# A change to a kernel

A Trainium2 kernel in Tile. Each change is traced through the code before it is run; then its result is given, and at the end why.

## The inputs

From the reference program:

~~~python
kernel_name = 'mk_xattn_ffn_d2_seqx_r4_8f97bb'
~~~

The reference program's inputs, by name, type and shape:

~~~text
x: float32 [32, 128, 256]
ctx_1024: float32 [32, 128, 256]
itok_BxS2_0_31: int32 [32, 128]
mask_BxS2_ff1: float32 [32, 128]
L0_xattn_Wq: float32 [256, 256]
L0_xattn_bq: float32 [256]
L0_xattn_Wk: float32 [256, 256]
L0_xattn_bk: float32 [256]
L0_xattn_Wv: float32 [256, 256]
L0_xattn_bv: float32 [256]
L0_xattn_Wo: float32 [256, 256]
L0_xattn_bo: float32 [256]
L0_ffn_router_w: float32 [8, 256]
L0_ffn_w1: float32 [8, 1024, 256]
L0_ffn_w2: float32 [8, 256, 1024]
L0_ffn_expert_scale: float32 [8]
L1_xattn_Wq_c: float32 [256, 256]
L1_xattn_bq_c: float32 [256]
L1_xattn_Wk_s: float32 [256, 256]
L1_xattn_bk_s: float32 [256]
L1_xattn_Wv_s: float32 [256, 256]
L1_xattn_bv_s: float32 [256]
L1_xattn_Wq_s: float32 [256, 256]
L1_xattn_bq_s: float32 [256]
L1_xattn_Wk_c: float32 [256, 256]
L1_xattn_bk_c: float32 [256]
L1_xattn_Wv_c: float32 [256, 256]
L1_xattn_bv_c: float32 [256]
L1_xattn_Wg: float32 [256, 512]
L1_xattn_bg: float32 [256]
L1_ffn_Wg: float32 [256, 8]
L1_ffn_bg: float32 [8]
L1_ffn_W1: float32 [8, 256, 1024]
L1_ffn_W2: float32 [8, 256, 1024]
L1_ffn_W3: float32 [8, 1024, 256]
~~~

## The kernel

This version passes the check below. Parts that the changes do not touch are left out, as marked.

~~~python
from contextlib import ExitStack
import concourse.bass as bass
import concourse.tile as tile
from concourse import mybir
from concourse.bass import IndirectOffsetOnAxis
from concourse.bass_types import dram_disjoint_views
from concourse.masks import make_identity
from concourse._compat import with_exitstack
F32 = mybir.dt.float32
F16 = mybir.dt.float16
BF16 = mybir.dt.bfloat16
I32 = mybir.dt.int32
# ... lines 13 to 16 left out
PSUM = bass.MemoryType.PSUM
DRAM = bass.MemoryType.DRAM
B, S, D = 32, 128, 256
T = B * S
NT = T // 128
G = 4
NG = NT // G
GT = G * 128
H, HD = 16, 16
# ... lines 26 to 46 left out
):
    nc = tc.nc
    V, A, P, Q, TE = nc.vector, nc.scalar, nc.gpsimd, nc.sync, nc.tensor
    const = ctx.enter_context(tc.tile_pool(name="const", bufs=1))
    dram = ctx.enter_context(tc.tile_pool(name="dram", bufs=1, space=DRAM))
    small = ctx.enter_context(tc.tile_pool(name="small", bufs=3))
    id32 = const.tile([128, 128], F32, name="id32")
# ... lines 54 to 56 left out
    ones16 = const.tile([128, 128], F16, name="ones16")
# ... lines 58 to 64 left out
    P.iota(iota8i, [[1, 8]], base=0, channel_multiplier=0)
# ... lines 66 to 68 left out
    P.iota(tokid, [[128, NT]], base=0, channel_multiplier=1)
    dumpid = const.tile([128, 1], I32, name="dumpid")
    P.iota(dumpid, [[0, 1]], base=DUMP, channel_multiplier=1)
# ... lines 72 to 81 left out
    P.iota(bi, [[1, NBLK]], base=0, channel_multiplier=0)
# ... lines 83 to 95 left out
        Q.dma_start(out=acc[T:T + 128, :], in_=pad[:, 0:D])
# ... lines 97 to 110 left out
    def split(ps, hi, lo, scale=None, bias=None):
        if bias is not None:
            A.activation(hi, ps, AF.Identity, bias=bias)
            V.scalar_tensor_tensor(lo, ps, bias, hi, ALU.add, ALU.subtract)
        elif scale is not None:
            A.activation(hi, ps, AF.Copy, scale=float(scale))
            V.scalar_tensor_tensor(lo, ps, float(scale), hi, ALU.mult, ALU.subtract)
        else:
            A.copy(hi, ps)
            V.tensor_tensor(lo, ps, hi, ALU.subtract)
    def mm3(ps, lhs, rhs, nk, first=True, last=True):
# ... lines 122 to 129 left out
    def load_w(pool, src, shape, scale, name, stp, stag="wstage", bufs=1):
        st = stp.tile([128] + shape, F32, name="wstage", tag=stag)
        Q.dma_start(out=st, in_=src)
# ... lines 133 to 135 left out
    def col(pool, src, name, n=2, scale=None):
        t = pool.tile([128, n], F32, name=name, bufs=1)
        Q.dma_start(out=t, in_=src)
        if scale is not None:
            V.tensor_scalar(t, t, float(scale), None, ALU.mult)
        return t
    def row(pool, src, name):
        n = src.shape[-1]
        t = pool.tile([128, n], F32, name=name, bufs=1)
        Q.dma_start(out=t, in_=src.to_broadcast([128, n]))
        return t
    psb = ctx.enter_context(tc.tile_pool(name="psb", bufs=2, space=PSUM))
    psm = ctx.enter_context(tc.tile_pool(name="psm", bufs=3, space=PSUM))
    psa = ctx.enter_context(tc.tile_pool(name="psa", bufs=1, space=PSUM))
    def interleave(*parts):
        order = sorted(
            ((i + 0.5) / len(p), n, i) for n, p in enumerate(parts) for i in range(len(p))
        )
        for _, n, i in order:
            parts[n][i]()
# ... lines 156 to 160 left out
    def timeline(items):
        for t, n, f in sorted((t, n, f) for n, (t, f) in enumerate(items)):
            k0 = len(nc.cur_bb.bb.instructions)
            f()
            if HOOK is not None:
                HOOK.append((t, n, [i.name for i in nc.cur_bb.bb.instructions[k0:]], f))
    def layernorm(pool, x4, name, act, keep=None):
# ... lines 168 to 175 left out
        P.tensor_tensor(rs, rs, nhalf, ALU.pow)
        if keep is not None:
            keep["mean"] = mv[:, :, 0]
            keep["sd"] = small.tile([128, G], F32, name="sd")
            V.scalar_tensor_tensor(keep["sd"], mv[:, :, 1], EPS, rs, ALU.add, ALU.mult)
        xn = pool.tile([128, G, D], F32, name=name, bufs=1)
        if act:
            nm = small.tile([128, G], F32, name="nmr")
            V.scalar_tensor_tensor(nm, mv[:, :, 0], -1.0, rs, ALU.mult, ALU.mult)
        for j in range(G):
            if act:
                A.activation(
                    xn[:, j, :], x4[:, j, :], AF.Identity, bias=nm[:, j:j + 1], scale=rs[:, j:j + 1]
                )
            else:
                V.tensor_scalar(
                    xn[:, j, :], x4[:, j, :], mv[:, j, 0:1], rs[:, j:j + 1],
                    ALU.subtract, ALU.mult,
                )
        return xn
    def layernorm_act(pool, x4, sums, name):
        mn = small.tile([128, G], F32, name="lnm")
        nm = small.tile([128, G], F32, name="lnb")
        V.tensor_scalar(mn, sums, -1.0 / D, None, ALU.mult)
        xn = pool.tile([128, G, D], F32, name=name, bufs=1)
        ss = small.tile([128, G], F32, name="lnss")
        for j in range(G):
            A.activation(
                xn[:, j, :], x4[:, j, :], AF.Square, bias=mn[:, j:j + 1],
                accum_out=ss[:, j:j + 1],
            )
        V.tensor_scalar(ss, ss, 1.0 / D, EPS, ALU.mult, ALU.add)
        P.tensor_tensor(ss, ss, nhalf, ALU.pow)
        V.tensor_tensor(nm, mn, ss, ALU.mult)
        for j in range(G):
            A.activation(
                xn[:, j, :], x4[:, j, :], AF.Identity, bias=nm[:, j:j + 1], scale=ss[:, j:j + 1]
            )
        return xn, mn, ss
    def transpose_split(xn, dst, c):
        ps = psm.tile([128, GT], F32, name="mm")
        for j in range(G):
            TE.transpose(ps[:, j * 128:(j + 1) * 128], xn[:, j, c * 128:(c + 1) * 128], id32)
        split(ps, dst[:, 0, c, :], dst[:, 1, c, :])
    def dispatch_chunks(pool, get_x, get_sum, g, logit, cum, views, base, prob, ext, nrows):
        st = {}
        def norm():
            st["xn"], st["mean"], st["rs"] = layernorm_act(pool, get_x(), get_sum(), "xnr")
        def payload():
            xn = st["xn"]
            pay = pool.tile([128, G, ROW], F32, name="pay")
            p16 = pay[:, :, 0:D].bitcast(F16)
            A.copy(p16[:, :, 0:D], xn)
            P.tensor_tensor(p16[:, :, D:2 * D], xn, p16[:, :, 0:D], ALU.subtract)
            P.tensor_copy(pay[:, :, 259:260].bitcast(I32), tokid[:, g * G:(g + 1) * G, None])
            st["pay"] = pay
            if not prob:
                st["xT"] = pool.tile([128, G, 4, 128], F16, name="payT", bufs=1)
        def transp(j2):
            p16 = st["pay"][:, :, 0:D].bitcast(F16)
            ps = psm.tile([128, 2, 4, 128], F16, name="mm")
            for j in range(2):
                for q in range(4):
                    TE.transpose(ps[:, j, q, :], p16[:, j2 * 2 + j, q * 128:(q + 1) * 128], id16)
            A.copy(st["xT"][:, j2 * 2:j2 * 2 + 2], ps)
        def logits():
            val = small.tile([128, G, 8], F32, name="val")
            logit(st, val)
            if prob:
                mx = small.tile([128, G], F32, name="rmx")
                V.tensor_reduce(mx, val, AX.X, ALU.max)
                V.tensor_tensor(val, val, mx[:, :, None].to_broadcast([128, G, 8]), ALU.subtract)
                A.activation(val, val, AF.Exp)
                V.tensor_reduce(mx, val, AX.X, ALU.add)
                V.reciprocal(mx, mx)
                V.tensor_tensor(val, val, mx[:, :, None].to_broadcast([128, G, 8]), ALU.mult)
            v8 = small.tile([128, G, 8], F32, name="v8")
            i8 = small.tile([128, G, 8], U32, name="i8")
            for j in range(G):
                V.max(v8[:, j, :], val[:, j, :])
                V.max_index(i8[:, j, :], v8[:, j, :], val[:, j, :])
# ... lines 257 to 259 left out
            V.tensor_tensor(
                oh, iota8[:, None, None, :].to_broadcast([128, G, 2, 8]),
                top[:, :, :, None].to_broadcast([128, G, 2, 8]), ALU.is_equal,
            )
            m = small.tile([128, G, 8], F16, name="msel")
            V.tensor_tensor(m, oh[:, :, 0, :], oh[:, :, 1, :], ALU.add)
            mc = small.tile([128, G + 1, 8], F16, name="mcum")
            V.tensor_copy(mc[:, 0, :], cum)
            for j in range(G):
                V.tensor_tensor(mc[:, j + 1, :], mc[:, j, :], m[:, j, :], ALU.add)
            V.tensor_copy(cum, mc[:, G, :])
            st.update(v8=v8, top=top, oh=oh, m=m, mc=mc)
        def weights():
            dv = small.tile([128, G], F32, name="dv")
            V.tensor_tensor(dv, st["v8"][:, :, 0], st["v8"][:, :, 1], ALU.subtract)
            A.activation(dv, dv, AF.Tanh, scale=0.5)
            wf = st["pay"][:, :, 256:259]
            ws = 0.5 / 64.0 / 128.0
            V.tensor_scalar(wf[:, :, 0], dv, ws, ws, ALU.mult, ALU.add)
            V.tensor_scalar(wf[:, :, 1], dv, -ws, ws, ALU.mult, ALU.add)
            V.tensor_copy(wf[:, :, 2], st["top"][:, :, 0])
            if prob:
                sel2 = small.tile([128, G, 2, 8], F32, name="sel2")
                V.tensor_tensor(
                    sel2, st["oh"], ext[:, None, None, :].to_broadcast([128, G, 2, 8]), ALU.mult
                )
                es = small.tile([128, G, 2], F32, name="essel")
                V.tensor_reduce(es, sel2, AX.X, ALU.add)
                V.tensor_tensor(wf[:, :, 0:2], wf[:, :, 0:2], es, ALU.mult)
        def rank():
            oh, m, mc = st["oh"], st["m"], st["mc"]
            rk = psm.tile([128, G, 8], F32, name="mm")
            TE.matmul(rk, tri, m, start=True, stop=False)
            TE.matmul(rk, ones16, mc[:, 0:G, :], start=False, stop=True)
            gp = small.tile([128, G, 8], F32, name="gpos")
            V.tensor_tensor(gp, rk, base[:, None, :].to_broadcast([128, G, 8]), ALU.add)
            if not prob:
                ov = small.tile([128, G, 8], F32, name="over")
                V.tensor_scalar(ov, rk, CAP - 0.5, BIG, ALU.is_ge, ALU.mult)
                V.tensor_tensor(gp, gp, ov, ALU.add)
            sel = small.tile([128, G, 2, 8], F32, name="selp")
            V.tensor_tensor(sel, oh, gp[:, :, None, :].to_broadcast([128, G, 2, 8]), ALU.mult)
            posf = small.tile([128, G, 2], F32, name="posf")
            V.tensor_reduce(posf, sel, AX.X, ALU.add)
            pos = small.tile([128, G, 2], I32, name="posi")
            V.tensor_copy(pos, posf)
            st["pos"] = pos
        def scatter(j, k):
            with behind(mybir.EngineType.Pool):
                P.indirect_dma_start(
                    out=views[(g * G + j) * 2 + k],
                    out_offset=IndirectOffsetOnAxis(ap=st["pos"][:, j, k:k + 1], axis=0),
                    in_=st["pay"][:, j, :], in_offset=None,
                    bounds_check=nrows - 1, oob_is_err=False,
                )
        ch = [(0.0, norm), (0.12, payload), (0.38, logits), (0.47, rank), (0.5, weights)]
        if not prob:
            ch += [(0.24, lambda: transp(0)), (0.28, lambda: transp(1))]
        return ch + [(0.62 + 0.1 * n, lambda n=n: scatter(n // 2, n % 2)) for n in range(2 * G)]
    cum2 = const.tile([128, 8], F16, name="cum2")
    P.memset(cum2, 0.0)
    cum4 = const.tile([128, 8], F16, name="cum4")
    P.memset(cum4, 0.0)
    rw = const.tile([128, 2, 2, 8], F16, name="rw")
    gw = const.tile([128, 2, 2, 8], F16, name="gw")
    for src, dst in ((rwT, rw), (gwT, gw)):
        st = small.tile([128, 2, 8], F32, name="rwst")
        Q.dma_start(out=st, in_=src)
        split(st, dst[:, 0], dst[:, 1], scale=64.0)
    es_b = row(const, escale, "es_b")
    gb_b = row(const, gb, "gb_b")
    def stage1(drain):
        with ExitStack() as c1:
            pd = c1.enter_context(tc.tile_pool(name="s1d", bufs=2, side="right", reuse_waits="tile"))
            pb = c1.enter_context(tc.tile_pool(name="s1b", bufs=2, side="right", reuse_waits="tile"))
            pp = pb
            ca = c1.enter_context(ExitStack())
            pa = ca.enter_context(tc.tile_pool(name="s1a", bufs=2, reuse_waits="tile"))
            d1 = c1.enter_context(tc.tile_pool(name="s1dr", bufs=2, space=DRAM))
            NS = 3
            wq = load_w(pa, wqT, [2, D], 2.0, "wq", pp, "p32")
            wkk = load_w(pa, wkT, [2, D], 2.0, "wk", pp, "p32")
            wv = load_w(pa, wvT, [2, D], 16.0, "wv", pp, "p32")
            wo = load_w(pd, woT, [2, D], 16.0, "wo", pp, "p32")
            bqc = col(pa, bq, "bqc", scale=2.0)
            bkc = col(pa, bk, "bkc", scale=2.0)
            bvc = col(pd, bv, "bvc", scale=16.0)
# ... lines 347 to 349 left out
            split(bo1, bo16[:, 0], bo16[:, 1], scale=256.0)
            rwo = pd.tile([128, 2, 2, 8], F16, name="rwo", bufs=1)
            won = load_w(pb, wo_n, [2, D], 16.0, "nv", pp, "p32", bufs=NS)
            rps = psm.tile([128, 2, 8], F32, name="mm")
# ... lines 354 to 358 left out
            split(rps, rwo[:, 0], rwo[:, 1], scale=1.0 / 16.0)
            boc = col(pd, bo_c, "boc")
            rw32 = pd.tile([128, 2, 2, 8], F32, name="rw32", bufs=1)
            Q.dma_start(out=rw32[:, :, 0, :], in_=rwT)
            V.tensor_tensor(
                rw32[:, :, 1, :], rw32[:, :, 0, :], boc[:, :, None].to_broadcast([128, 2, 8]), ALU.mult
            )
            one32 = pd.tile([128, 128], F32, name="one32", bufs=1)
            P.memset(one32, 1.0)
            rsp = psm.tile([128, 2, 8], F32, name="mm")
            for c in range(2):
                TE.matmul(rsp, one32, rw32[:, c], start=c == 0, stop=c == 1)
# ... lines 371 to 384 left out
            V.tensor_reduce(fn, sq.rearrange("p k t -> p t k"), AX.X, ALU.add)
# ... lines 386 to 392 left out
            tp = psb.tile([128, 5, 128], F16, name="big")
            for k in range(5):
                TE.transpose(tp[:, k, :], ax[:, 4 * k:4 * k + 4, :], id16)
# ... lines 396 to 402 left out
            V.tensor_scalar(mrow, mrow, -1.0, 1.0, ALU.mult, ALU.add)
# ... lines 404 to 406 left out
            V.tensor_tensor(mh[:, 1], mrow, mh[:, 0], ALU.subtract)
# ... lines 408 to 411 left out
            qa = [pb.tile([128, 8, GT], F16, name=f"qa{i}", bufs=1) for i in range(NS)]
            ka = [pb.tile([128, 8, GT], F16, name=f"ka{i}", bufs=1) for i in range(NS)]
            cr = pb.tile([3, GT], F16, name="crow", bufs=1)
            P.memset(cr, 16.0)
            P.memset(cr[0:1, :], -32768.0)
# ... lines 417 to 419 left out
            for i in range(NS):
                P.memset(vh[i][..., HD:HD + 1], 1.0)
                P.memset(vl[i][..., HD:HD + 1], 0.0)
                P.memset(vf[i][..., HD:HD + 1], 1.0)
                for par in range(2):
                    o = 64 * par
                    Q.dma_start(
                        out=qa[i][o + 9:o + 12], in_=cr[:, None, :].to_broadcast([3, 8, GT])
                    )
                    Q.dma_start(
                        out=ka[i][o:o + 1], in_=cr[0:1, None, :].to_broadcast([1, 8, GT])
                    )
                    Q.dma_start(
                        out=ka[i][o + 60:o + 61], in_=cr[1:2, None, :].to_broadcast([1, 8, GT])
                    )
            def tok(v):
                return v[:, :, None].to_broadcast([128, G, 8])
            def exp_(v):
                return v[:, None, :].to_broadcast([128, G, 8])
            S1 = [dict() for _ in range(NG)]
            def chunksA(g):
                s = S1[g]
                qg, kg, vhg, vlg, vfg = qa[g % NS], ka[g % NS], vh[g % NS], vl[g % NS], vf[g % NS]
                gs = slice(g * GT, (g + 1) * GT)
                def load():
                    s["x4"] = pa.tile([128, G, D], F32, name="x4")
                    Q.dma_start(out=s["x4"], in_=x[gs, :].rearrange("(j p) d -> p j d", p=128))
                    s["c32"] = pa.tile([128, 2, GT], F32, name="c32", bufs=1)
                    Q.dma_start(out=s["c32"], in_=ctxT[:, gs].rearrange("(c p) t -> p c t", p=128))
                def rows():
                    for par in range(2):
                        o = 64 * par
                        Q.dma_start(
                            out=qg[o:o + 9], in_=auxs[0:9, None, gs].to_broadcast([9, 8, GT])
                        )
                        Q.dma_start(
                            out=kg[o + 1:o + 10], in_=auxs[9:18, None, gs].to_broadcast([9, 8, GT])
# ... lines 457 to 460 left out
                def differ():
                    ps = psm.tile([128, G, 128], F32, name="mm")
                    for b in range(G):
                        bs = slice(b * 128, (b + 1) * 128)
# ... lines 465 to 468 left out
                    cp = psm.tile([128, G], F32, name="mm")
# ... lines 470 to 476 left out
                    s["cT"] = pa.tile([128, 2, 2, GT], F16, name="cT")
                    A.copy(s["cT"][:, 0], s["c32"])
                    P.tensor_tensor(s["cT"][:, 1], s["c32"], s["cT"][:, 0], ALU.subtract)
                    Q.dma_start(out=ctxs[g], in_=s["cT"])
                def norm():
                    s["xn"] = layernorm(pa, s["x4"], "xn", True, s)
                    s["xT"] = pa.tile([128, 2, 2, GT], F16, name="xT")
                def proj(w, src, bc, oc, nm):
                    if oc == 0:
                        s[nm] = pa.tile([128, 2, 2, GT], F16, name="qksb")
                    sb = s[nm]
                    ps = psm.tile([128, GT], F32, name="mm")
# ... lines 489 to 508 left out
                    ps = psm.tile([128, G, 8], F32, name="mm")
# ... lines 510 to 519 left out
                def val(j2):
                    ps = psm.tile([128, 2, D], F32, name="mm")
                    for j in range(2):
                        t = j2 * 2 + j
                        mm3(
                            ps[:, j, :], lambda a, k: s["cT"][:, a, k, t * 128:(t + 1) * 128],
                            lambda b, k: wv[:, b, k, :], 2,
                        )
                    for j in range(2):
                        t = j2 * 2 + j
                        pv = ps[:, j, :].rearrange("p (r u s d) -> p u r s d", r=2, u=2, d=HD)
                        split(pv[:, 0], vhg[:, t, :, :, 0:HD], vlg[:, t, :, :, 0:HD])
                        A.copy(vfg[:, t, :, :, 0:HD], pv[:, 1])
# ... lines 533 to 535 left out
                    ps = psm.tile([128, 2, H, HD], F32, name="mm")
# ... lines 537 to 559 left out
            def chunksB(g):
                s = S1[g]
                qg, kg = qa[g % NS], ka[g % NS]
                def unit(b, sh):
                    if b == 0 and sh == 0:
                        s["mx"] = small.tile([128, G, 2, 8], F32, name="mx")
                    bs = slice(b * 128, (b + 1) * 128)
                    ps = psb.tile([128, 2, 4, 128], F32, name="big")
# ... lines 568 to 584 left out
                    tp = psm.tile([16, G, 128], F16, name="mm")
# ... lines 586 to 597 left out
            def chunksC(g):
                s = S1[g]
                qg, kg, vhg, vlg, vfg = qa[g % NS], ka[g % NS], vh[g % NS], vl[g % NS], vf[g % NS]
                def score(b, sh):
                    bs = slice(b * 128, (b + 1) * 128)
                    ps = psb.tile([128, 2, 4, 128], F32, name="big")
                    for si in range(4):
                        for par in range(2):
                            o, t = 64 * par, sh * 4 + si
                            TE.matmul(
                                ps[:, par, si, :], kg[o:o + 61, t, bs], qg[o:o + 61, t, bs],
                                start=True, stop=True,
                            )
                    p32 = pb.tile([128, 2, 4, 128], F32, name="p32")
                    A.activation(p32, ps, AF.Exp, scale=1.0 / 16.0)
                    if sh:
                        s["p", b, sh] = p32, None
                        return
                    ph = p32.bitcast(BF16).rearrange("p r s (t two) -> p r s t two", two=2)[..., 1]
                    pl = pb.tile([128, 2, 4, 128], F16, name="pl")
                    P.tensor_tensor(pl, p32, ph, ALU.subtract)
                    s["p", b, sh] = ph, pl
                def weigh(b, sh):
                    if b == 0 and sh == 0:
                        s["at"] = pb.tile([128, G, D], F32, name="at")
                    if sh == 0:
                        s["av"] = psa.tile([128, H, HD + 1], F32, name="av")
                    av = s["av"]
# ... lines 626 to 637 left out
                def fin(b):
                    av, em = s["av"], s["em"][:, b, :]
# ... lines 640 to 646 left out
                    at = s["at"][:, b].rearrange("p (h d) -> p h d", d=HD)
# ... lines 648 to 655 left out
                ch = []
# ... lines 657 to 663 left out
            def chunksD(g):
                s = S1[g]
                gs = slice(g * GT, (g + 1) * GT)
                def tr(c):
# ... lines 668 to 671 left out
                    ps = psm.tile([128, GT], F32, name="mm")
# ... lines 673 to 678 left out
                    ps = psm.tile([128, 2, D], F32, name="mm")
# ... lines 680 to 699 left out
                def store():
                    Q.dma_start(out=acc[gs, :].rearrange("(j p) d -> p j d", p=128), in_=s["x1"])
                ch = [
# ... lines 703 to 706 left out
                    ps = psm.tile([128, G, 8], F32, name="mm")
# ... lines 708 to 720 left out
            ch = [
# ... lines 722 to 726 left out
            timeline(ch + drain)
    def block_in(pool, xs, nt, pst, psname):
        n = nt * 128
        xT = pool.tile([128, 4, n], F16, name="bxT")
        x16 = xs[:, :, 0:D].bitcast(F16)
        ps = pst.tile([128, 4, n], F16, name=psname)
        for j in range(nt):
            for q in range(4):
                TE.transpose(ps[:, q, j * 128:(j + 1) * 128], x16[:, j, q * 128:(q + 1) * 128], id16)
        A.copy(xT, ps)
        return xT
    def row_weight(xs, nt, esc):
# ... lines 739 to 742 left out
        V.tensor_tensor(d[:, 0:nt], f[:, :, 0], f[:, :, 1], ALU.subtract)
        V.tensor_tensor(w[:, 0:nt], w[:, 0:nt], d[:, 0:nt], ALU.mult)
        V.tensor_tensor(w[:, 0:nt], w[:, 0:nt], f[:, :, 1], ALU.add)
        return w
    def down(pool, gt, w, xs, j, rwt, dst):
        y = psm.tile([128, D], F32, name="mm")
# ... lines 749 to 752 left out
        A.activation(ys, y, AF.Copy, scale=rwt[:, j:j + 1])
        P.indirect_dma_start(
# ... lines 755 to 757 left out
            bounds_check=T + 127, oob_is_err=True, compute_op=ALU.add,
        )
    def stage2():
        with ExitStack() as c2:
            wp = c2.enter_context(tc.tile_pool(name="s2w", bufs=2, reuse_waits="tile"))
            xp = c2.enter_context(tc.tile_pool(name="s2x", bufs=3, reuse_waits="tile"))
            hp = c2.enter_context(tc.tile_pool(name="s2h", bufs=2, reuse_waits="tile"))
            tp = psm.tile([128, 8], F32, name="mm")
            TE.matmul(tp, ones16, cum2, start=True, stop=True)
# ... lines 767 to 769 left out
            V.tensor_scalar(toti, tot, float(RB - 1), None, ALU.add)
# ... lines 771 to 775 left out
            for e in range(E):
                V.tensor_tensor(cb[:, e + 1:e + 2], cb[:, e:e + 1], nb[:, e:e + 1], ALU.add)
            ge = const.tile([128, NBLK, 8], F32, name="ge")
            V.tensor_tensor(
                ge, bf[:, :, None].to_broadcast([128, NBLK, 8]),
                cb[:, None, 1:9].to_broadcast([128, NBLK, 8]), ALU.is_ge,
            )
            be = const.tile([128, NBLK], F32, name="be")
            V.tensor_reduce(be, ge, AX.X, ALU.add)
            V.tensor_tensor(ge, ge, nb[:, None, :].to_broadcast([128, NBLK, 8]), ALU.mult)
            br = const.tile([128, NBLK], F32, name="br")
            V.tensor_reduce(br, ge, AX.X, ALU.add)
            V.tensor_tensor(br, bf, br, ALU.subtract)
            V.tensor_scalar(br, br, float(RB), None, ALU.mult)
            V.scalar_tensor_tensor(br, be, float(REG), br, ALU.mult, ALU.add)
# ... lines 791 to 794 left out
            V.tensor_tensor(tails, tot, base2, ALU.add)
            last = []
            def after(n):
                return tc.issue_after(last[-n].ins) if len(last) >= n else ExitStack()
            for e in range(E):
                r = Q.value_load(tails[0:1, e:e + 1], min_val=0, max_val=PADROW - RB)
                ld = Q.dma_start(
                    out=v2[2 * NT + e][bass.ds(r, RB), :].rearrange("(j p) c -> p j c", p=128),
                    in_=pad[:, None, :].to_broadcast([128, RB // 128, ROW]),
                )
            last.append(ld)
            blk = [dict() for _ in range(NBLK)]
            def xload(i):
# ... lines 808 to 814 left out
                last.append(ld)
            def loads(i):
# ... lines 817 to 825 left out
                last.append(ld)
            def wsplit(i, nm, k):
                s = blk[i]
                src = s[nm + "32"]
                if k == 0:
                    s[nm] = wp.tile([128, 2] + list(src.shape[1:]), F16, name=nm)
                n = src.shape[1] // 2
                sl = slice(k * n, k * n + n)
                split(src[:, sl], s[nm][:, 0, sl], s[nm][:, 1, sl], scale=64.0)
            def xin(i):
                s = blk[i]
                s["xT"] = block_in(xp, s["xs"], 2, psm, "mm")
# ... lines 838 to 841 left out
            def up(i, f4):
                s = blk[i]
                wa, xT = s["wa"], s["xT"]
                ps = psb.tile([128, 4, RB], F32, name="big")
                for fi in range(4):
                    fc = f4 * 4 + fi
                    mm3(
                        ps[:, fi, :], lambda a, k: wa[:, a, k, fc * 128:(fc + 1) * 128],
                        lambda b, k: xT[:, b * 2 + k, :], 2,
                    )
                fs = slice(f4 * 4, f4 * 4 + 4)
                g = s["g32"][:, fs, :]
                A.activation(g, ps, AF.Tanh, scale=0.5 / 64.0)
                V.scalar_tensor_tensor(g, g, 1.0, ps, ALU.add, ALU.mult)
                V.tensor_tensor(s["gt"][1][:, fs, :], g, s["gt"][0][:, fs, :], ALU.subtract)
# ... lines 857 to 859 left out
            ch = []
            for i in range(NBLK):
                ch += [
                    (i - 2.9, lambda i=i: xload(i)), (i - 2.2, lambda i=i: loads(i)),
                    (i - 1.3, lambda i=i: wsplit(i, "wa", 0)), (i - 1.05, lambda i=i: wsplit(i, "wa", 1)),
                    (i - 0.6, lambda i=i: xin(i)),
                    (i + 0.0, lambda i=i: up(i, 0)), (i + 0.5, lambda i=i: up(i, 1)),
                    (i + 0.3, lambda i=i: wsplit(i, "wb", 0)), (i + 0.6, lambda i=i: wsplit(i, "wb", 1)),
                    (i + 1.25, lambda i=i: dn(i, 0)), (i + 1.75, lambda i=i: dn(i, 1)),
                ]
            timeline(ch)
# ... lines 871 to 887 stand in the diff
            w_b = load_w(s3w["cp"], wb, [2, D], 4.0, "mwb", s3w["cp"])
            m = s3w["w3p"].tile([128, 2, 2, D], F16, name=nm)
            for ic in range(2):
                ps = psm.tile([128, D], F32, name="mm")
                mm3(
                    ps, lambda a, k: w_a[:, a, k, ic * 128:(ic + 1) * 128],
                    lambda b, k: w_b[:, b, k, :], 2,
                )
                split(ps, m[:, 0, ic, :], m[:, 1, ic, :], scale=0.25)
            bc = col(s3w["w3p"], ba, nm + "bc")
            bh = s3w["w3p"].tile([128, 2, 2], F16, name=nm + "bh")
            split(bc, bh[:, 0], bh[:, 1])
            u = s3w["w3p"].tile([128, 2], F32, name=nm + "u")
            for jc in range(2):
                ps = psm.tile([128, 1], F32, name="mm")
                mm3(
                    ps, lambda a, k: w_b[:, a, k, jc * 128:(jc + 1) * 128],
                    lambda b, k: bh[:, b, k:k + 1], 2,
                )
                V.tensor_copy(u[:, jc:jc + 1], ps)
            s3w[nm], s3w[nm + "u"] = m, u
        return [
# ... lines 910 to 915 stand in the diff
        Q.dma_start(out=cT, in_=ctxs[g])
        a2 = cp.tile([128, 2, 2, GT], F16, name="pa2")
        for jc in range(2):
            ps = psm.tile([128, GT], F32, name="mm")
            mm3(
                ps, lambda a, k: s3w["m2"][:, a, k, jc * 128:(jc + 1) * 128],
                lambda b, k: cT[:, b, k, :], 2,
            )
            split(ps, a2[:, 0, jc, :], a2[:, 1, jc, :], bias=s3w["m2u"][:, jc:jc + 1])
        Q.dma_start(out=a2s[g], in_=a2)
        vs = cp.tile([128, G, 2, D], F16, name="pvs")
        for j2 in range(2):
            ps = psm.tile([128, 2, D], F32, name="mm")
            for j in range(2):
# ... lines 930 to 944 stand in the diff
                gs = slice(g * GT, (g + 1) * GT)
                def load():
                    s["x4"] = io.tile([128, G, D], F32, name="x4")
                    Q.dma_start(out=s["x4"], in_=acc[gs, :].rearrange("(j p) d -> p j d", p=128))
                    s["cT"] = io.tile([128, 2, 2, GT], F16, name="cT")
                    Q.dma_start(out=s["cT"], in_=ctxs[g])
                    s["a2"] = io.tile([128, 2, 2, GT], F16, name="a2")
                    Q.dma_start(out=s["a2"], in_=a2s[g])
                    s["vs"] = io.tile([128, G, 2, D], F16, name="vs")
                    Q.dma_start(out=s["vs"], in_=vss[g])
                def norm():
                    s["xn"] = layernorm(wk, s["x4"], "xn", True)
                    s["xT"] = wk.tile([128, 2, 2, GT], F16, name="xT")
                    s["b1"] = wk.tile([128, 2, 2, GT], F16, name="b1")
                    s["vc"] = wk.tile([128, G, 2, D], F16, name="vc")
                def projb(jc):
                    ps = psm.tile([128, GT], F32, name="mm")
                    mm3(
                        ps, lambda a, k: s3w["m1"][:, a, k, jc * 128:(jc + 1) * 128],
                        lambda b, k: s["xT"][:, b, k, :], 2,
                    )
                    split(ps, s["b1"][:, 0, jc, :], s["b1"][:, 1, jc, :], bias=s3w["m1u"][:, jc:jc + 1])
                def val(j2):
                    ps = psm.tile([128, 2, D], F32, name="mm")
                    for j in range(2):
# ... lines 970 to 982 stand in the diff
                def score(b):
                    if b == 0:
                        s["sp"] = psb.tile([128, G, 2, 128], F32, name="big")
                    sp, b1, a2, cT, xT = s["sp"], s["b1"], s["a2"], s["cT"], s["xT"]
                    bs = slice(b * 128, (b + 1) * 128)
                    mm3(sp[:, b, 0, :], lambda a, k: b1[:, a, k, bs], lambda c, k: cT[:, c, k, bs], 2)
                    mm3(sp[:, b, 1, :], lambda a, k: a2[:, a, k, bs], lambda c, k: xT[:, c, k, bs], 2)
                def soft():
# ... lines 991 to 995 left out
                    s["p3"] = wk.tile([128, G, 2, 128], F32, name="p3")
                    for b in range(G):
                        for d in range(2):
                            A.activation(
                                s["p3"][:, b, d, :], sp[:, b, d, :], AF.Exp, scale=1.0 / 64.0,
                                bias=mx[:, b, d:d + 1], accum_out=den[:, b, d:d + 1],
                            )
                    s["rin"] = small.tile([128, G, 2], F32, name="rin3")
                    V.tensor_scalar(s["rin"], den, 64.0, None, ALU.mult)
                    V.reciprocal(s["rin"], s["rin"])
                def tr():
                    s["pt"] = wk.tile([128, 2, G, 2, 128], F16, name="pT")
                    tp = psb.tile([128, G, 2, 128], F32, name="big")
                    for b in range(G):
# ... lines 1010 to 1016 stand in the diff
                def av(b):
                    if b == 0:
                        s["cs"] = wk.tile([128, G, 2, D], F32, name="cs")
                        s["gi"] = wk.tile([128, 2, 4, GT], F16, name="gi")
                    ps = psm.tile([128, 2, D], F32, name="mm")
                    for d, vv in ((0, s["vs"]), (1, s["vc"])):
                        mm3(
                            ps[:, d, :], lambda a, k: s["pt"][:, a, b, d, :],
                            lambda c, k: vv[:, b, c, :], 1,
                        )
# ... lines 1027 to 1049 stand in the diff
                    ps = psm.tile([128, 2, D], F32, name="mm")
                    for j in range(2):
                        t = j2 * 2 + j
                        mm3(
                            ps[:, j, :], lambda a, k: s["gi"][:, a, k, t * 128:(t + 1) * 128],
                            lambda b, k: s3w["wg"][:, b, k, :], 4,
                        )
                    z = wk.tile([128, 2, D], F32, name="z")
                    V.scalar_tensor_tensor(
                        z, ps, 1.0 / 16.0, s3w["bgb"][:, None, :].to_broadcast([128, 2, D]),
                        ALU.mult, ALU.add,
                    )
                    A.activation(z, z, AF.Tanh, scale=0.5)
                    V.scalar_tensor_tensor(z, z, 1.0, s["dd"][:, js, :], ALU.add, ALU.mult)
                    if j2 == 0:
                        s["sum"] = small.tile([128, G], F32, name="sumx")
                    for j in range(2):
                        t = j2 * 2 + j
                        V.scalar_tensor_tensor(
                            s["x3"][:, t, :], z[:, j, :], 0.5, s["xb"][:, t, :], ALU.mult, ALU.add,
                            accum_out=s["sum"][:, t:t + 1],
# ... lines 1071 to 1078 stand in the diff
                    return []
                def logit(st, val):
                    xT = st["xT"]
                    ps = psm.tile([128, G, 8], F32, name="mm")
                    for j in range(G):
                        mm3(ps[:, j, :], lambda a, k: xT[:, j, a * 2 + k, :], lambda b, k: gw[:, b, k, :], 2)
# ... lines 1085 to 1099 stand in the diff
            st4 = c4.enter_context(tc.tile_pool(name="s4st", bufs=3, reuse_waits="tile"))
            xp = c4.enter_context(tc.tile_pool(name="s4x", bufs=2, reuse_waits="tile"))
            hp = c4.enter_context(tc.tile_pool(name="s4h", bufs=3, reuse_waits="tile"))
            U = [dict(e=e, t0=t0, nt=nt) for e in range(E) for t0, nt in ((0, 3), (3, 2))]
            W = [dict() for _ in range(E)]
            WS = (("wa", e1, [2, F]), ("wb", e2, [2, F]), ("wc", e3, [8, D]))
            def wload(e, n):
                nm, src, shape = WS[n]
                s = W[e]
                s[nm + "32"] = st4.tile([128] + shape, F32, name="w32")
                Q.dma_start(out=s[nm + "32"], in_=src[e])
                s[nm] = wp.tile([128, 2] + shape, F16, name=nm)
# ... lines 1112 to 1120 stand in the diff
                r0 = s["e"] * CAP + s["t0"] * 128
                s["xs"] = xp.tile([128, s["nt"], ROW], F32, name="xs4t", bufs=4)
                Q.dma_start(
                    out=s["xs"], in_=xs4[r0:r0 + n, :].rearrange("(j p) c -> p j c", p=128)
                )
            def xin(u):
                s = U[u]
                s["xT"] = block_in(xp, s["xs"], s["nt"], psb, "big")
                s["rwt"] = row_weight(s["xs"], s["nt"], iota8[:, s["e"]:s["e"] + 1])
# ... lines 1130 to 1133 left out
            def up(u, fc):
# ... lines 1135 to 1137 left out
                xT = s["xT"]
                ps = psb.tile([128, 2, 512], F32, name="big")
                for k2, ww in ((0, w["wa"]), (1, w["wb"])):
                    mm3(
                        ps[:, k2, 0:n], lambda a, k: ww[:, a, k, fc * 128:(fc + 1) * 128],
                        lambda b, k: xT[:, b * 2 + k, :], 2,
                    )
                g = s["g32"][:, fc, :]
                A.activation(g, ps[:, 0, 0:n], AF.Tanh, scale=0.5 / 64.0)
                V.scalar_tensor_tensor(g, g, 1.0, ps[:, 0, 0:n], ALU.add, ALU.mult)
                V.scalar_tensor_tensor(g, g, 1.0 / 64.0, ps[:, 1, 0:n], ALU.mult, ALU.mult)
                V.tensor_tensor(s["gt"][1][:, fc, :], g, s["gt"][0][:, fc, :], ALU.subtract)
# ... lines 1150 to 1152 left out
            ch = []
            start = [e * 5.0 + k * 3.0 for e in range(E) for k in range(2)]
            for u, s in enumerate(U):
                t, n, e = start[u], s["nt"], s["e"]
                ch += [(t - 5.5, lambda u=u: xload(u)), (t - 0.7, lambda u=u: xin(u))]
                ch += [(t + n * fc / 8.0, lambda u=u, fc=fc: up(u, fc)) for fc in range(8)]
                ch += [(t + n * 1.15 + 0.6 * j, lambda u=u, j=j: dn(u, j)) for j in range(n)]
            for e in range(E):
                t = e * 5.0
# ... lines 1162 to 1170 stand in the diff
        def open3():
            s3w["w3p"] = c3.enter_context(tc.tile_pool(name="s3w", bufs=1, reuse_waits="tile"))
            s3w["cp"] = cc.enter_context(tc.tile_pool(name="s3c", bufs=1, reuse_waits="tile"))
        drain = []
        if 3 in stages:
            drain = [(NG, open3)]
            drain += [(NG + 0.1 + 0.2 * n, f) for n, f in enumerate(stage3_weights())]
            drain += [(NG + 0.7 + 0.4 * g, lambda g=g: context_part(g)) for g in range(NG)]
        if 1 in stages:
            stage1(drain)
        else:
# ... lines 1182 to 1184 left out
            with tc.tile_pool(name="cp", bufs=2) as cpp:
                for g in range(NG):
                    gs = slice(g * GT, (g + 1) * GT)
# ... lines 1188 to 1190 left out
                    if 3 in stages:
                        c32 = cpp.tile([128, 2, GT], F32, name="c32")
                        Q.dma_start(out=c32, in_=ctxT[:, gs].rearrange("(c p) t -> p c t", p=128))
                        cT = cpp.tile([128, 2, 2, GT], F16, name="cT")
                        split(c32, cT[:, 0], cT[:, 1])
                        Q.dma_start(out=ctxs[g], in_=cT)
            timeline(drain)
# ... lines 1198 to 1203 left out
        Q.dma_start(out=out[0:T], in_=acc[0:T])
    if 4 in stages:
        stage4()
def _layout(inputs):
# ... lines 1208 to 1211 left out
    def kmaj(w):
        k, n = w.shape
        return c(w.reshape(k // 128, 128, n).transpose(1, 0, 2))
    def ekmaj(w):
        e, k, n = w.shape
# ... lines 1217 to 1222 left out
    return {
# ... lines 1224 to 1239 left out
        "wv_sT": kmaj(f[q + "Wv_s"].T), "bv_s": colv(f[q + "bv_s"]), "bv_sr": rowv(f[q + "bv_s"]),
        "wq_s": kmaj(f[q + "Wq_s"]), "bq_s": colv(f[q + "bq_s"]),
        "wk_c": kmaj(f[q + "Wk_c"]),
        "wv_cT": kmaj(f[q + "Wv_c"].T), "bv_c": colv(f[q + "bv_c"]), "bv_cr": rowv(f[q + "bv_c"]),
# ... lines 1244 to 1247 left out
def kernel(**inputs):
# ... lines 1249 to 1252 left out
    args = {
        k: nc.dram_tensor(f"in_{k}", a.shape, mybir.dt.from_np(a.dtype), kind="ExternalInput").ap()
# ... lines 1255 to 1261 left out
~~~

## The check

Each version is built for the chip and then run in the instruction-level simulator with its race detector on. The run must end, and the outputs must be finite and agree with the reference within bounds. A version can fail by a data race, a semaphore race, a deadlock, NaN or inf, wrong values, a read of memory that it has not written, or a refusal by the build. The simulator fills memory that was never written with NaN and refuses most reads of bytes that still belong to an earlier tile. Tile gives a tile its slot at its first write; tiles of one tag take their slots in the order in which the code first writes them, while other ready work may be reordered; a deadlock over slots is found when the kernel is built.

## Change 1, to the kernel above

~~~diff
--- before.py
+++ after.py
@@ -871,17 +871,15 @@
     s3w = {}
     def stage3_weights():
         def vals():
+            for nm, b in (("bsr", bv_sr), ("bcr", bv_cr)):
+                r = s3w["w3p"].tile([1, D], F32, name=nm + "f")
+                Q.dma_start(out=r, in_=b)
+                s3w[nm] = s3w["w3p"].tile([1, 2, D], F16, name=nm)
+                split(r, s3w[nm][:, 0], s3w[nm][:, 1], scale=64.0)
             s3w["wvs"] = load_w(s3w["w3p"], wv_sT, [2, D], 64.0, "wvs", s3w["cp"])
             s3w["wvc"] = load_w(s3w["w3p"], wv_cT, [2, D], 64.0, "wvc", s3w["cp"])
         def gate():
             s3w["wg"] = load_w(s3w["w3p"], wgT, [4, D], 16.0, "wg", s3w["cp"])
-            s3w["bs"] = col(s3w["w3p"], bv_s, "bsc")
-            s3w["bc"] = col(s3w["w3p"], bv_c, "bcc")
-            bsb = row(s3w["w3p"], bv_sr, "bsb")
-            s3w["bcb"] = row(s3w["w3p"], bv_cr, "bcb")
-            dbb = s3w["w3p"].tile([128, D], F32, name="dbb")
-            P.tensor_tensor(dbb, bsb, s3w["bcb"], ALU.subtract)
-            s3w["dbb"] = dbb
             s3w["bgb"] = row(s3w["w3p"], bg, "bgb")
         def product(nm, wa, wb, ba):
             w_a = load_w(s3w["cp"], wa, [2, D], 4.0, "mwa", s3w["cp"])
@@ -910,6 +908,9 @@
             lambda: product("m2", wq_s, wk_c, bq_s), vals,
             lambda: product("m1", wq_c, wk_s, bq_c), gate,
         ]
+    def addrow(ps, r):
+        for hl in range(2):
+            TE.matmul(ps, ones16[0:1, :], r[:, hl, :], start=False, stop=hl == 1)
     def context_part(g):
         cp = s3w["cp"]
         cT = cp.tile([128, 2, 2, GT], F16, name="pcT")
@@ -930,15 +931,15 @@
                 t = j2 * 2 + j
                 mm3(
                     ps[:, j, :], lambda a, k: cT[:, a, k, t * 128:(t + 1) * 128],
-                    lambda b, k: s3w["wvs"][:, b, k, :], 2,
-                )
+                    lambda b, k: s3w["wvs"][:, b, k, :], 2, last=False,
+                )
+                addrow(ps[:, j, :], s3w["bsr"])
             split(ps, vs[:, j2 * 2:j2 * 2 + 2, 0, :], vs[:, j2 * 2:j2 * 2 + 2, 1, :])
         Q.dma_start(out=vss[g], in_=vs)
     def stage3():
         with ExitStack() as c3:
             io = c3.enter_context(tc.tile_pool(name="s3io", bufs=2, reuse_waits="tile"))
             wk = c3.enter_context(tc.tile_pool(name="s3wk", bufs=2, reuse_waits="tile"))
-            bch = [s3w["bs"][:, 0:1], s3w["bs"][:, 1:2], s3w["bc"][:, 0:1], s3w["bc"][:, 1:2]]
             S3 = [dict() for _ in range(NG)]
             def chunksA(g):
                 s = S3[g]
@@ -970,13 +971,16 @@
                         t = j2 * 2 + j
                         mm3(
                             ps[:, j, :], lambda a, k: s["xT"][:, a, k, t * 128:(t + 1) * 128],
-                            lambda b, k: s3w["wvc"][:, b, k, :], 2,
-                        )
+                            lambda b, k: s3w["wvc"][:, b, k, :], 2, last=False,
+                        )
+                        addrow(ps[:, j, :], s3w["bcr"])
                     split(ps, s["vc"][:, j2 * 2:j2 * 2 + 2, 0, :], s["vc"][:, j2 * 2:j2 * 2 + 2, 1, :])
                 return [
-                    load, norm, lambda: transpose_split(s["xn"], s["xT"], 0),
-                    lambda: transpose_split(s["xn"], s["xT"], 1),
-                    lambda: projb(0), lambda: projb(1), lambda: val(0), lambda: val(1),
+                    (-1.0, load), (0.0, norm),
+                    (0.12, lambda: transpose_split(s["xn"], s["xT"], 0)),
+                    (0.18, lambda: transpose_split(s["xn"], s["xT"], 1)),
+                    (0.3, lambda: projb(0)), (0.4, lambda: projb(1)),
+                    (0.5, lambda: val(0)), (0.6, lambda: val(1)),
                 ]
             def chunksB(g):
                 s = S3[g]
@@ -1010,7 +1014,7 @@
                         for d in range(2):
                             TE.transpose(tp[:, b, d, :], s["p3"][:, b, d, :], id32)
                     split(tp, s["pt"][:, 0], s["pt"][:, 1])
-                return [lambda b=b: score(b) for b in range(G)] + [soft, tr]
+                return [(1.0 + 0.1 * b, lambda b=b: score(b)) for b in range(G)] + [(1.45, soft), (1.7, tr)]
             def chunksC(g):
                 s = S3[g]
                 gs = slice(g * GT, (g + 1) * GT)
@@ -1027,23 +1031,21 @@
                         A.activation(
                             s["cs"][:, b, d, :], ps[:, d, :], AF.Copy, scale=s["rin"][:, b, d:d + 1]
                         )
-                def gtr(c):
-                    ps = psm.tile([128, GT], F32, name="mm")
-                    for b in range(G):
-                        TE.transpose(
-                            ps[:, b * 128:(b + 1) * 128],
-                            s["cs"][:, b, c // 2, (c % 2) * 128:(c % 2) * 128 + 128], id32,
-                        )
-                    split(ps, s["gi"][:, 0, c, :], s["gi"][:, 1, c, :], bias=bch[c])
+                def gtr(d):
+                    ps = psb.tile([128, 2, GT], F32, name="big")
+                    for c in range(2):
+                        for b in range(G):
+                            TE.transpose(
+                                ps[:, c, b * 128:(b + 1) * 128],
+                                s["cs"][:, b, d, c * 128:c * 128 + 128], id32,
+                            )
+                    split(ps, s["gi"][:, 0, 2 * d:2 * d + 2, :], s["gi"][:, 1, 2 * d:2 * d + 2, :])
                 def mix():
                     cs = s["cs"]
-                    dd = wk.tile([128, G, D], F32, name="dd")
-                    P.tensor_tensor(dd, cs[:, :, 0, :], cs[:, :, 1, :], ALU.subtract)
-                    P.tensor_tensor(dd, dd, s3w["dbb"][:, None, :].to_broadcast([128, G, D]), ALU.add)
-                    xb = wk.tile([128, G, D], F32, name="xb3")
-                    P.tensor_tensor(xb, s["x4"], s3w["bcb"][:, None, :].to_broadcast([128, G, D]), ALU.add)
-                    P.tensor_tensor(xb, xb, cs[:, :, 1, :], ALU.add)
-                    s["dd"], s["xb"] = dd, xb
+                    s["dd"] = wk.tile([128, G, D], F32, name="dd")
+                    P.tensor_tensor(s["dd"], cs[:, :, 0, :], cs[:, :, 1, :], ALU.subtract)
+                    s["xb"] = wk.tile([128, G, D], F32, name="xb3")
+                    P.tensor_tensor(s["xb"], s["x4"], cs[:, :, 1, :], ALU.add)
                     s["x3"] = io.tile([128, G, D], F32, name="x3")
                 def gate(j2):
                     js = slice(j2 * 2, j2 * 2 + 2)
@@ -1071,8 +1073,9 @@
                         )
                 def store():
                     Q.dma_start(out=out[gs, :].rearrange("(j p) d -> p j d", p=128), in_=s["x3"])
-                return [lambda b=b: av(b) for b in range(G)] + [lambda c=c: gtr(c) for c in range(4)] + [
-                    mix, lambda: gate(0), lambda: gate(1), store
+                return [(2.0 + 0.1 * b, lambda b=b: av(b)) for b in range(G)] + [
+                    (2.45, lambda: gtr(0)), (2.52, lambda: gtr(1)), (2.5, mix),
+                    (2.8, lambda: gate(0)), (2.95, lambda: gate(1)), (3.0, store),
                 ]
             def chunksD(g):
                 if 4 not in stages:
@@ -1085,15 +1088,14 @@
                     V.scalar_tensor_tensor(
                         val, ps, 1.0 / 64.0, gb_b[:, None, :].to_broadcast([128, G, 8]), ALU.mult, ALU.add
                     )
-                return [f for _, f in sorted(dispatch_chunks(
+                return [(3.05 + t, f) for t, f in dispatch_chunks(
                     wk, lambda: S3[g]["x3"], lambda: S3[g]["sum"], g, logit, cum4, v4, base4,
                     False, None, E * CAP
-                ), key=lambda c: c[0])]
-            for i in range(-2, NG + 1):
-                interleave(*[
-                    f(k) for f, k in ((chunksC, i), (chunksD, i - 1), (chunksB, i + 1), (chunksA, i + 2))
-                    if 0 <= k < NG
-                ])
+                )]
+            timeline([
+                (g + t, f) for g in range(NG)
+                for part in (chunksC, chunksD, chunksB, chunksA) for t, f in part(g)
+            ])
     def stage4():
         with ExitStack() as c4:
             wp = c4.enter_context(tc.tile_pool(name="s4w", bufs=2, reuse_waits="tile"))
@@ -1112,9 +1114,10 @@
             def wsplit(e, n, k):
                 nm, src, shape = WS[n]
                 s = W[e]
-                h = shape[0] // 2
-                sl = slice(k * h, k * h + h)
-                split(s[nm + "32"][:, sl], s[nm][:, 0, sl], s[nm][:, 1, sl], scale=64.0)
+                m = shape[0] * shape[1] // 4
+                def part(v):
+                    return v.rearrange("p a b -> p (a b)")[:, k * m:(k + 1) * m]
+                split(part(s[nm + "32"]), part(s[nm][:, 0]), part(s[nm][:, 1]), scale=64.0)
             def xload(u):
                 s = U[u]
                 n = s["nt"] * 128
@@ -1162,9 +1165,7 @@
                 for n, at in ((0, -4.0), (1, -2.6), (2, -1.0)):
                     ch += [
                         (t + at - 0.8, lambda e=e, n=n: wload(e, n)),
-                        (t + at, lambda e=e, n=n: wsplit(e, n, 0)),
-                        (t + at + 0.7, lambda e=e, n=n: wsplit(e, n, 1)),
-                    ]
+                    ] + [(t + at + 0.35 * k, lambda e=e, n=n, k=k: wsplit(e, n, k)) for k in range(4)]
             timeline(ch)
     with ExitStack() as c3:
         cc = ExitStack()
~~~

### Trace

1. The hunks in order.
- `vals`: new tiles `bsrf`, `bcrf` [1, 256] F32 and `bsr`, `bcr` [1, 2, 256] F16 in pool `s3w`, filled by a DMA and `split(..., scale=64.0)`.
- `gate`: `bs`, `bc`, `bsb`, `bcb`, `dbb` removed.
- `addrow`: two matmuls with `ones16[0:1, :]`, `start=False`, into a `psm` tile.
- `context_part` and `val`: `mm3(..., last=False)`, then `addrow`.
- `bch` removed; chunksA to chunksD return timed chunks.
- `gtr(d)`: from `psm` "mm" [128, 512] to `psb` "big" [128, 2, 512] F32, no bias.
- `mix`: bias adds removed.
- `interleave` replaced by `timeline`.
- Stage 4 `wsplit`: four flat quarters instead of two halves.

2. Is the algebra kept? The old `gi` was `cs + bias`, so `cs` has true scale. `wvs` carries 64, and `rin` is 1/(64·den). New `vs` = 64(V + bv_s). `p3` sums to `den` through `accum_out`, so `cs` = P·V/den + bv_s. In `av`, d=0 uses `vs` and d=1 uses `vc`; old `bch` gave `bs` to c=0,1 (d=0) and `bc` to c=2,3 (d=1). The new code adds `bsr` to `vs` and `bcr` to `vc`, the same pairing. Old `dd` = cs0 − cs1 + bs − bc and old `xb` = x4 + bcb + cs1; both equal the new forms with biased `cs`. `gtr(d)` writes `gi[:, :, 2d + c]` from `cs[:, b, d, c*128:...]`, the old `c // 2`, `c % 2` mapping.

3. Are the bias rows written before being read? The drain list runs product at 8.1, `vals` at 8.3, and the first `context_part(0)` at 8.7, so `s3w["bsr"]` exists. `bv_sr` was fed to `row`, which broadcast it to [128, n], so it is a single row of 256 matching `r`. `split` writes hi to `[:, 0]` and lo to `[:, 1]`, covering all of [1, 2, 256]. Both SBUF inputs of the `scalar_tensor_tensor` start at partition 0. Names differ per trip, so `bufs=1` tags do not collide.

4. Does `addrow` accumulate? lhsT is [1, 128], rhs [1, 256], both F16 at partition 0, output [128, 256]: every row receives the bias. `ps` [128, 2, 256] F32 is 2 KiB, one bank holding j=0 and j=1. The Trainium skill, "PSUM — Partial Sum Buffer", states that a first matmul clears the written-bits of the whole bank, not the data. Order: mm3(j=0) start, addrow(j=0) twice, mm3(j=1) start, addrow(j=1). Group 0 ends before group 1 clears its bits, and matmuls complete in program order on TensorE per "TensorE: Matmul & The Clock Gate". The bits of columns j*256.. are set by mm3 when addrow adds. The body of `mm3` is left out; its signature shows `last`. The K=1 matmul starts at row 0, as the K=128 ones do, so no second row tile position writes the bank. Stage 1 builds `bo16` by the same split, but its use is left out.

5. `gtr(d)`: [128, 2, 512] F32 is 4 KiB, two banks. `sp` [128, 4, 2, 128] F32 under "big" is already 4 KiB, so PSUM does not grow. Each transpose writes 128 columns within one bank; 2×4 transposes cover the tile. `split` has one PSUM input on VectorE, and the views [128, 2, 512] match.

6. Does "big" with `bufs=2` deadlock? Fractions within a period i: score(0) of group i−1 at .0 allocates `sp`, scores run to .3, `soft` reads at .45, `gtr(0)` of group i−2 at .45, `gtr(1)` at .52, `tr` at .7. A tie at .45: g + 1.45 against (g − 1) + 2.45 may differ by rounding; on equality the lower index n, the earlier group's `gtr(0)`, goes first. In either order `gtr(0)` takes the second slot while `sp` holds the first, and releases after its own split. `gtr(1)` comes after `soft` in program order. At most two tiles are live.

7. Pool `io`, `bufs=2`: `x4` is written by `load` at g − 1.0 and last read by `mix` at g + 2.5. Old schedule: load(g) opened trip g − 2 and mix(g) sat at (8.5/12) of trip g; old load(2) sat at 0.06 of trip 0, before mix(0), so two slots were already oversubscribed and load(2) waited for mix(0). New: load(2) at 1.0 and load(3) at 2.0 both precede mix(0) at 2.5. Oversubscription alone is therefore tolerated, since the scheduler defers a waiting instruction and reorders other ready work. The question is whether mix(0) needs anything behind load(2).

8. Group 0's chain to `mix`: load, norm, transposes, projb, val, score, soft, tr, av. Every tile on it must be first-written after earlier tiles of its tag. Tag "mm" is shared across groups. norm(2) at 2.0 needs `x4`(2), which needs mix(0). Then `transpose_split` of group 2 allocates "mm" at 2.12 and 2.18, and projb(0) at 2.3. Its first write is a transpose of `xn`(2), which waits for mix(0).

9. Group 0's `av(b)` allocate "mm" at 2.0, 2.1, 2.2, 2.3. av(2) at 2.2 follows the group-2 tiles of 2.12 and 2.18 in the order of tag "mm". mix(0) reads `cs[:, :, 0, :]` and `cs[:, :, 1, :]` for all b, including av(2) and av(3). Cycle: `x4`(2) slot ← mix(0) `xb` ← `cs` b=2 ← av(2) "mm" first write ← "mm" of transpose_split(2) at 2.12 ← `xn`(2) ← `x4`(2).

10. Test against the passing order. Old trip 0 held C(0), B(1), A(2). A has 8 chunks: load 0.0625, norm 0.19, transposes 0.31, 0.44, projb 0.56. C has 12: av at 0.04, 0.125, 0.21, 0.29; gtr at 0.375, 0.46, 0.54, 0.625; mix at 0.71. All four av precede the first transpose at 0.31, and `mix` needs `cs` and `x4`, not gtr. The old order thus avoided this cycle narrowly. The new times put av(2) and av(3) behind it. `x4` is allocated without a `bufs` override, so two slots hold: `x4`(0) and `x4`(1), and `x4`(1) is released only by mix(1), later still, after av(1, b) at 3.0 onward, also behind 2.12 in "mm".

11. Stage 4 `wsplit`: wa and wb are [2, F]; `wa` is indexed up to 8×128, so F = 1024 and m = 512; wc gives 8·256/4 = 512. `s[nm][:, 0]` is contiguous in (a b), so the merge is legal, and k = 0..3 cover 2048 elements. Last quarters land at t − 2.95, t − 1.55, t + 0.05; wa and wb precede up at t, and wc precedes the first dn at t + 3.45.

12. The bias folding, `gtr` and `wsplit` hold. The cycle of step 9 follows from the first-write order of tag "mm" and two `x4` slots, on every schedule, first at groups 0 and 2. The build is expected to report a deadlock over slots.

Verdict before the run: it deadlocks (chance of passing: 14 in 100).

### Result

The version deadlocked.

~~~text
DeadlockException: Deadlock detected!
Tile vs_13894 (needed by I-13895, InstDMACopy from kernel.py::955) is waiting for a slot of tag 'vs' (without tag= or offset=, a tile's tag is its name) of pool 's3io' (bufs=2); all of that tag's slots are held by vs_13749, vs_13780.
Tile x4_13888 (needed by I-13889, InstDMACopy from kernel.py::949) is waiting for a slot of tag 'x4' (without tag= or offset=, a tile's tag is its name) of pool 's3io' (bufs=2); all of that tag's slots are held by x4_13743, x4_13774.
Tile cT_14386 (needed by I-14387, InstDMACopy from kernel.py::951) is waiting for a slot of tag 'cT' (without tag= or offset=, a tile's tag is its name) of pool 's3io' (bufs=2); all of that tag's slots are held by cT_13890, cT_14079.
Tile a2_14388 (needed by I-14389, InstDMACopy from kernel.py::953) is waiting for a slot of tag 'a2' (without tag= or offset=, a tile's tag is its name) of pool 's3io' (bufs=2); all of that tag's slots are held by a2_13892, a2_14081.
Tile big_14262 (needed by I-14263, InstMatmult from kernel.py::1015) is waiting for a slot of tag 'big' (without tag= or offset=, a tile's tag is its name) of pool 'psb' (bufs=2); all of that tag's slots are held by big_14180, big_14231.
If the tiles on a line above must be live at the same time, raise bufs= for their tag or give some of them another tag.
  line 1259, in kernel: with tile.TileContext(nc, schedule_with_timeline_sim=True) as tc:
~~~

## Trying a fix

Step 9 found it. `x4_13888` is `x4`(2), both slots of `s3io` held by `x4_13743` and `x4_13774`, groups 0 and 1. The `vs`, `cT`, `a2` and `big_14262` lines follow from it. `norm`(2) at 2.0 precedes `mix`(0) at 2.5, so three `x4` slots are needed.

~~~diff
--- before.py
+++ after.py
@@ -946,5 +946,5 @@
                 gs = slice(g * GT, (g + 1) * GT)
                 def load():
-                    s["x4"] = io.tile([128, G, D], F32, name="x4")
+                    s["x4"] = io.tile([128, G, D], F32, name="x4", bufs=3)
                     Q.dma_start(out=s["x4"], in_=acc[gs, :].rearrange("(j p) d -> p j d", p=128))
                     s["cT"] = io.tile([128, 2, 2, GT], F16, name="cT")
~~~

With three slots `x4`(2) loads without `mix`(0), so the transposes of group 2 release "mm" to `av`(2). `x4`(3) waits for `mix`(0) at 2.5, before `norm`(3) at 3.0. The other two-slot tags release before their next tile is needed: `vs` at 2.3, `vc` before 2.5. The slot costs 4 KiB per partition; printed stage 3 tiles leave likely room. Left-out lines and the untested `addrow` numerics remain the risks. Chance of passing: 85 in 100.

The patched version passed the check.

The run confirms that a third `x4` slot removes the deadlock, and the build, race checks and outputs passed; the patched version was not run on a chip. The patch cures the fault for the check and keeps every line of the change. It gives up 4 KiB per partition. `x4`(3) still waits for `mix`(0), without a cycle. That `norm`(2) precedes `mix`(0) does not by itself make a third slot necessary, as the try says: it did so in the old order too, where two slots sufficed. The third slot is one way to break the cycle; the order of the "mm" first writes is its other half. The pass covers `addrow`, `gtr(d)` and the quartered `wsplit` together; none was tested alone.

## Why change 1 failed

The deciding rule is Tile's: a tile gets its slot at its first write, and tiles of one tag are first written in code order. The message does not name the "mm" link of the cycle; it comes from the code. Before the change, the same two slots sufficed because all four `av` chunks (up to 0.29) preceded the first transpose (0.31).

On a chip. The build stops while the instructions are being ordered, so no program exists and nothing reaches a chip.

The trace in hindsight. Step 9 decided it, and step 10 named what protected the original order; both hold.

Step 6 holds in program order, but the message shows both "big" slots stuck, likely behind av(2). Step 7 followed only `x4`; the message lists `vs`, `cT` and `a2` too, which wait without closing a cycle of their own.

Step 4 rested on the left-out body of `mm3`, and step 3 inferred the shape of `bv_sr` from `row`. The deadlocked build did not test the accumulation of step 4. The patched version keeps both, along with `gtr(d)` and the quartered `wsplit`, and passed with them. No second fault showed.

To carry over. When a Tile pipeline is retimed, count the live tiles of each tag from first write to last read. Where the count exceeds `bufs`, check that the chunk releasing the slot does not need, directly or through other work, a tile of a shared tag, such as "mm", that comes in the order of first writes after a tile of that tag whose first write depends on the waiting tile.
